# A change to a kernel

A Trainium2 kernel in Tile. Each change is traced through the code before it is run; then its result is given, and at the end why.

## The inputs

The reference program's inputs, by name, type and shape:

~~~text
x: float32 [64, 256, 256]
ctx_1024: float32 [64, 120, 256]
g_xattn: float32 [2]
g_ffn: float32 [2]
L0_xattn_Wq: float32 [1024, 256]
L0_xattn_Wk: float32 [1024, 256]
L0_xattn_Wv: float32 [1024, 256]
L0_xattn_Wo: float32 [256, 1024]
L0_xattn_bo: float32 [256]
L0_ffn_gate_w: float32 [256, 8]
L0_ffn_gate_b: float32 [8]
L0_ffn_expert_w: float32 [8, 256, 256]
L0_ffn_expert_b: float32 [8, 256]
L1_xattn_wq: float32 [256, 256]
L1_xattn_bq: float32 [256]
L1_xattn_wk: float32 [256, 256]
L1_xattn_bk: float32 [256]
L1_xattn_wv: float32 [256, 256]
L1_xattn_bv: float32 [256]
L1_xattn_wo: float32 [256, 256]
L1_xattn_bo: float32 [256]
L1_ffn_router_indices: int32 [512, 2]
L1_ffn_routing_weights: float32 [512, 8]
L1_ffn_gate_up_proj: float32 [8, 256, 512]
L1_ffn_gate_up_proj_bias: float32 [8, 512]
L1_ffn_down_proj: float32 [8, 256, 256]
L1_ffn_down_proj_bias: float32 [8, 256]
~~~

## The kernel

This version passes the check below.

~~~python
from contextlib import ExitStack
from itertools import product
import concourse.bass as bass
import concourse.tile as tile
from concourse import mybir
from concourse.masks import make_identity
from concourse._compat import with_exitstack
F32 = mybir.dt.float32
I32 = mybir.dt.int32
AF = mybir.ActivationFunctionType
ALU = mybir.AluOpType
AX = mybir.AxisListType
P = 128
D = 256
NQ = 256
NK = 120
NB = 2
NT = NB * NQ // P
TOK = NB * NQ
CTX = NB * NK
H0, D0 = 16, 64
H1, D1 = 16, 16
NC0 = H0 * D0 // P
NE = 8
VW = 2 * D1
EPS = 1e-5
THRESHOLD = 0.1
ALPHA = 1.702
LIMIT = 7.0
@with_exitstack
def kernel_body(
    ctx: ExitStack,
    tc: tile.TileContext,
    x,
    ctxT,
    g,
    wqT0,
    wkT0,
    wvT0,
    woT0,
    bo0,
    gate_w,
    gate_b,
    expert_w,
    expert_b,
    wq1,
    bq1,
    wk1,
    bk1,
    wv1,
    bv1,
    wo1,
    bo1,
    ridx,
    rw,
    gu_w,
    gu_b,
    dn_w,
    dn_b,
    out,
    n_groups,
):
    nc = tc.nc
    PSUM = bass.MemoryType.PSUM
    const = ctx.enter_context(tc.tile_pool(name="const", bufs=1))
    wp = ctx.enter_context(tc.tile_pool(name="weights", bufs=1))
    xp = ctx.enter_context(tc.tile_pool(name="x", bufs=3))
    cp = ctx.enter_context(tc.tile_pool(name="ctx", bufs=3))
    lnp = ctx.enter_context(tc.tile_pool(name="ln", bufs=2))
    xnp = ctx.enter_context(tc.tile_pool(name="xn", bufs=1))
    t4 = ctx.enter_context(tc.tile_pool(name="t4", bufs=4))
    qp = ctx.enter_context(tc.tile_pool(name="q", bufs=2))
    kp = ctx.enter_context(tc.tile_pool(name="k", bufs=2))
    vp = ctx.enter_context(tc.tile_pool(name="v", bufs=2))
    exp_f = ctx.enter_context(tc.tile_pool(name="exp_f", bufs=4))
    exp_b = ctx.enter_context(tc.tile_pool(name="exp_b", bufs=4))
    atp = ctx.enter_context(tc.tile_pool(name="attnT", bufs=8))
    aop = ctx.enter_context(tc.tile_pool(name="ao", bufs=1))
    bdp = ctx.enter_context(tc.tile_pool(name="bd", bufs=2))
    sm = ctx.enter_context(tc.tile_pool(name="small", bufs=4))
    ps_s = ctx.enter_context(tc.tile_pool(name="ps_s", bufs=2, space=PSUM))
    ps_m = ctx.enter_context(tc.tile_pool(name="ps_m", bufs=4, space=PSUM))
    def mm_psum():
        return ps_m.tile([P, 512], F32, tag="mm", name="mm")
    def t_psum():
        return ps_m.tile([P, 512], F32, tag="mm", name="tp")
    xv = x.rearrange("(b p c) d -> p b (c d)", p=P, c=NQ // P)
    ov = out.rearrange("(b p c) d -> p b (c d)", p=P, c=NQ // P)
    ctxv = ctxT.rearrange("(k p) n -> p k n", p=P)
    def load_group(gi):
        xt = xp.tile([P, NT, D], F32, tag="x", name="xt")
        nc.sync.dma_start(
            out=xt.rearrange("p (b c) d -> p b (c d)", b=NB),
            in_=xv[:, gi * NB : (gi + 1) * NB, :],
        )
        ct = cp.tile([P, 2, CTX], F32, tag="ct", name="ct")
        nc.sync.dma_start(out=ct, in_=ctxv[:, :, gi * CTX : (gi + 1) * CTX])
        return xt, ct
    first = load_group(0)
    def weight(ap, name, k):
        n = ap.shape[-1]
        t = wp.tile([P, k, n], F32, tag=name, name=name)
        nc.sync.dma_start(out=t, in_=ap.rearrange("(k p) n -> p k n", p=P))
        return t
    def rows(ap, name):
        n = ap.shape[-1]
        t = const.tile([P, n], F32, tag=name, name=name)
        nc.sync.dma_start(out=t, in_=ap.partition_broadcast(P))
        return t
    def plain(ap, name, dtype=F32):
        t = const.tile(list(ap.shape), dtype, tag=name, name=name)
        nc.sync.dma_start(out=t, in_=ap)
        return t
    ident = const.tile([P, P], F32, tag="ident", name="ident")
    make_identity(nc, ident)
    mhalf = const.tile([P, NT], F32, tag="mhalf", name="mhalf")
    nc.gpsimd.memset(mhalf, -0.5)
    wk0_s = weight(wkT0, "wk0", 2)
    wv0_s = weight(wvT0, "wv0", 2)
    wq0_s = weight(wqT0, "wq0", 2)
    g_s = rows(g, "g")
    bo0_s = rows(bo0, "bo0")
    wo0_s = weight(woT0, "wo0", NC0)
    gw_s = weight(gate_w, "gw", 2)
    gb_s = rows(gate_b, "gb")
    ew_s = wp.tile([P, 2, NE, D], F32, tag="ew", name="ew")
    for k in range(2):
        nc.sync.dma_start(
            out=ew_s[:, k], in_=expert_w[:, k * P : (k + 1) * P, :].rearrange("e p n -> p e n")
        )
    def padded(ap, name):
        t = const.tile([P, ap.shape[-1]], F32, tag=name, name=name)
        nc.gpsimd.memset(t, 0.0)
        nc.sync.dma_start(out=t[: ap.shape[0], :], in_=ap)
        return t
    eb_s = padded(expert_b, "eb")
    wT = const.tile([P, TOK], F32, tag="wT", name="wT")
    nc.gpsimd.memset(wT, 0.0)
    wq1_s = weight(wq1, "wq1", 2)
    wk1_s = weight(wk1, "wk1", 2)
    wv1_s = weight(wv1, "wv1", 2)
    wo1_s = weight(wo1, "wo1", 2)
    bq1_s = plain(bq1, "bq1")
    bk1_s = plain(bk1, "bk1")
    bv1_s = rows(bv1, "bv1")
    bo1_s = rows(bo1, "bo1")
    tg = const.tile([P, 4], F32, tag="tg", name="tg")
    nc.scalar.activation(tg, g_s, AF.Tanh)
    tg_x0, tg_x1, tg_f0, tg_f1 = (tg[:, i : i + 1] for i in range(4))
    nc.vector.tensor_scalar(bo0_s, bo0_s, tg_x0, None, ALU.mult)
    nc.vector.tensor_scalar(bo1_s, bo1_s, tg_x1, None, ALU.mult)
    hmask8 = const.tile([P, 8], F32, tag="hmask8", name="hmask8")
    nc.gpsimd.memset(hmask8, 1.0)
    nc.gpsimd.affine_select(
        out=hmask8, in_=hmask8, compare_op=ALU.is_ge, fill=0.0,
        base=0, pattern=[[-D1, 8]], channel_multiplier=1,
    )
    nc.gpsimd.affine_select(
        out=hmask8, in_=hmask8, compare_op=ALU.is_ge, fill=0.0,
        base=D1 - 1, pattern=[[D1, 8]], channel_multiplier=-1,
    )
    hmask = const.tile([P, 2], F32, tag="hmask", name="hmask")
    nc.gpsimd.tensor_tensor(hmask, hmask8[:, 0:2], hmask8[:, 2:4], ALU.add)
    nc.gpsimd.tensor_tensor(hmask, hmask, hmask8[:, 4:6], ALU.add)
    nc.gpsimd.tensor_tensor(hmask, hmask, hmask8[:, 6:8], ALU.add)
    vsp = []
    for i in range(2):
        t = const.tile([NK, NB, H1 // 2, 2 * VW], F32, tag=f"vsp{i}", name=f"vsp{i}")
        nc.gpsimd.memset(t, 0.0)
        vsp.append(t)
    def layernorm_T(xt):
        st = lnp.tile([P, NT, 6], F32, tag="st", name="st")
        mv = lnp.tile([P, NT, 2], F32, tag="mv", name="mv")
        for t in range(NT):
            nc.vector.bn_stats(out=st[:, t, :], in_=xt[:, t, :])
            nc.vector.bn_aggr(out=mv[:, t, :], in_=st[:, t, :])
        rstd = lnp.tile([P, NT], F32, tag="rstd", name="rstd")
        nc.gpsimd.tensor_scalar(rstd, mv[:, :, 1], EPS, None, ALU.add)
        nc.gpsimd.tensor_tensor(rstd, rstd, mhalf, ALU.pow)
        yield 0.5
        xn = xnp.tile([P, NT, D], F32, tag="xn", name="xn")
        for t in range(NT):
            nc.vector.tensor_scalar(
                xn[:, t, :], xt[:, t, :], mv[:, t, 0:1], rstd[:, t : t + 1],
                ALU.subtract, ALU.mult,
            )
        yield 0.5
        xnT = t4.tile([P, 2, TOK], F32, tag="t4", name="xnT")
        for k in range(2):
            tp = t_psum()
            for t in range(NT):
                nc.tensor.transpose(
                    tp[:, t * P : (t + 1) * P], xn[:, t, k * P : (k + 1) * P], ident
                )
            nc.scalar.copy(xnT[:, k, :], tp)
            yield 0.5
        return xnT
    def softmax(sp, scale, pool):
        sv = sp[:, :, : 4 * NK].rearrange("p j (c n) -> p j c n", n=NK)
        mx = sm.tile([P, 2, 4], F32, tag="mx", name="mx")
        nc.vector.tensor_reduce(mx, sv, AX.X, ALU.max)
        ex = pool.tile([P, 2, 4, NK], F32, tag="ex", name="ex")
        nc.vector.tensor_tensor(
            ex, sv, mx.unsqueeze(3).to_broadcast([P, 2, 4, NK]), ALU.subtract
        )
        nc.scalar.activation(ex, ex, AF.Exp, scale=scale)
        s = sm.tile([P, 2, 4], F32, tag="sum", name="sum")
        nc.vector.tensor_reduce(s, ex, AX.X, ALU.add)
        nc.vector.reciprocal(s, s)
        nc.gpsimd.tensor_tensor(
            ex, ex, s.unsqueeze(3).to_broadcast([P, 2, 4, NK]), ALU.mult
        )
        return ex
    def score_psum():
        return [ps_s.tile([P, 2, 512], F32, tag="sp", name="sp") for _ in range(2)]
    def transposed(blocks):
        tp = t_psum()
        for o, block in enumerate(blocks):
            nc.tensor.transpose(tp[:NK, o * P : (o + 1) * P], block, ident)
        aT = atp.tile([NK, 2, NQ], F32, tag="aT", name="aT")
        nc.scalar.copy(aT.rearrange("p j n -> p (j n)"), tp[:NK, :])
        return aT
    def project_out(xt, ts, aoT, w, n, gate):
        ps = mm_psum()
        for i in range(2):
            for c in range(n):
                nc.tensor.matmul(
                    ps[:, i * D : (i + 1) * D],
                    lhsT=aoT[:, c, i * P : (i + 1) * P],
                    rhs=w[:, c, :],
                    start=(c == 0),
                    stop=(c == n - 1),
                )
            if n > 2 and i == 0:
                yield 0.43 * n
        xs = xt[:, ts : ts + 2, :].rearrange("p t d -> p (t d)")
        nc.vector.scalar_tensor_tensor(xs, ps, gate, xs, ALU.mult, ALU.add)
        yield 0.43 * n
    def add_bias(xt, gated_bias):
        nc.gpsimd.tensor_tensor(
            xt, xt, gated_bias.unsqueeze(1).to_broadcast([P, NT, D]), ALU.add
        )
    def context0(ct):
        kT = kp.tile([P, NC0, CTX], F32, tag="kT", name="kT", bufs=1)
        for c2 in range(NC0 // 2):
            ps = mm_psum()
            for i in range(2):
                c = c2 * 2 + i
                for k in range(2):
                    nc.tensor.matmul(
                        ps[:, i * CTX : (i + 1) * CTX],
                        lhsT=wk0_s[:, k, c * P : (c + 1) * P],
                        rhs=ct[:, k, :],
                        start=(k == 0),
                        stop=(k == 1),
                    )
            nc.scalar.copy(
                kT[:, c2 * 2 : c2 * 2 + 2, :].rearrange("p c n -> p (c n)"), ps[:, : 2 * CTX]
            )
            yield 1.6
        vs = []
        for b in range(NB):
            v = vp.tile([NK, H0 * D0], F32, tag="v0", name="v0")
            for n in range(2):
                ps = mm_psum()
                for k in range(2):
                    nc.tensor.matmul(
                        ps[:NK, :],
                        lhsT=ct[:, k, b * NK : (b + 1) * NK],
                        rhs=wv0_s[:, k, n * 512 : (n + 1) * 512],
                        start=(k == 0),
                        stop=(k == 1),
                    )
                nc.scalar.copy(v[:, n * 512 : (n + 1) * 512], ps[:NK, :])
                yield 1.7
            vs.append(v)
        return kT, vs
    def attention0(xt, xnT, kT, vs):
        nch = NC0 // 2
        def queries(b, hf):
            qT = qp.tile([P, nch, NQ], F32, tag="qT", name="qT")
            for c2 in range(nch // 2):
                ps = mm_psum()
                for i in range(2):
                    c = hf * nch + c2 * 2 + i
                    for k in range(2):
                        nc.tensor.matmul(
                            ps[:, i * NQ : (i + 1) * NQ],
                            lhsT=wq0_s[:, k, c * P : (c + 1) * P],
                            rhs=xnT[:, k, b * NQ : (b + 1) * NQ],
                            start=(k == 0),
                            stop=(k == 1),
                        )
                nc.scalar.copy(
                    qT[:, c2 * 2 : c2 * 2 + 2, :].rearrange("p c n -> p (c n)"), ps
                )
                yield 1.7
            return qT
        def scores(b, hf, qT):
            sps = score_psum()
            for u in (1, 0):
                for i in range(2):
                    ci = u * 2 + i
                    for t, j in product(range(2), range(2)):
                        o = (t * 2 + i) * NK
                        r = slice(j * D0, (j + 1) * D0)
                        nc.tensor.matmul(
                            sps[u][:, j, o : o + NK],
                            lhsT=qT[r, ci, t * P : (t + 1) * P],
                            rhs=kT[r, hf * nch + ci, b * NK : (b + 1) * NK],
                            start=True,
                            stop=True,
                        )
            exs = {u: softmax(sps[u], D0**-0.5, exp_f) for u in (1, 0)}
            yield 1.8
            return exs
        def attend(b, hf, exs, aoT):
            aTs = {}
            for c in reversed(range(nch)):
                ex = exs[c // 2]
                aTs[c] = transposed(
                    [ex[:, j, t * 2 + c % 2, :] for j in range(2) for t in range(2)]
                )
                yield 0.45
            pss = [mm_psum() for _ in range(nch // 2)]
            for c in range(nch):
                for j in range(2):
                    h = 2 * (hf * nch + c) + j
                    nc.tensor.matmul(
                        pss[c // 2][j * D0 : (j + 1) * D0, c % 2 * NQ : (c % 2 + 1) * NQ],
                        lhsT=vs[b][:, h * D0 : (h + 1) * D0],
                        rhs=aTs[c][:, j, :],
                        start=True,
                        stop=True,
                    )
            for c2 in range(nch // 2):
                c = hf * nch + c2 * 2
                nc.scalar.copy(
                    aoT[:, c : c + 2, :], pss[c2].rearrange("p (i n) -> p i n", i=2)
                )
            yield 2.2
        def finish(b, hf, exs):
            yield from attend(b, hf, exs, aoT[b])
            if hf == 1:
                yield from project_out(xt, b * 2, aoT[b], wo0_s, NC0, tg_x0)
        add_bias(xt, bo0_s)
        aoT = {}
        before = None
        for b in range(NB):
            aoT[b] = aop.tile([P, NC0, NQ], F32, tag="ao0", name="ao0")
            for hf in range(2):
                qT = yield from queries(b, hf)
                exs = yield from scores(b, hf, qT)
                if before is not None:
                    yield from finish(*before)
                before = (b, hf, exs)
        yield from finish(*before)
    def add_weighted_bias(xt, w, bias):
        tp = t_psum()
        for t in range(NT):
            nc.tensor.transpose(tp[:NE, t * P : (t + 1) * P], w[:, t, :], ident)
        nc.scalar.copy(wT[:NE, :], tp[:NE, :])
        yield 0.5
        for tt in range(NT // 2):
            ps = mm_psum()
            for i in range(2):
                t = tt * 2 + i
                nc.tensor.matmul(
                    ps[:, i * D : (i + 1) * D],
                    lhsT=wT[:, t * P : (t + 1) * P],
                    rhs=bias,
                    start=True,
                    stop=True,
                )
            xs = xt[:, tt * 2 : tt * 2 + 2, :].rearrange("p t d -> p (t d)")
            nc.vector.tensor_tensor(xs, ps, xs, ALU.add)
            yield 0.9
    def ffn0(xt):
        xnT = yield from layernorm_T(xt)
        ps = mm_psum()
        for t in range(NT):
            for k in range(2):
                nc.tensor.matmul(
                    ps[:, t * NE : (t + 1) * NE],
                    lhsT=xnT[:, k, t * P : (t + 1) * P],
                    rhs=gw_s[:, k, :],
                    start=(k == 0),
                    stop=(k == 1),
                )
        full = [P, NT, NE]
        w = sm.tile(full, F32, tag="w", name="w")
        s = sm.tile([P, NT], F32, tag="ws", name="ws")
        z = sm.tile([P, NT], F32, tag="wz", name="wz")
        wide = s.unsqueeze(2).to_broadcast(full)
        nc.vector.tensor_tensor(
            w, ps[:, : NT * NE].rearrange("p (t e) -> p t e", t=NT),
            gb_s.unsqueeze(1).to_broadcast(full), ALU.add,
        )
        nc.vector.tensor_reduce(s, w, AX.X, ALU.max)
        nc.vector.tensor_tensor(w, w, wide, ALU.subtract)
        nc.scalar.activation(w, w, AF.Exp)
        yield 1.8
        nc.vector.tensor_reduce(s, w, AX.X, ALU.add)
        nc.vector.reciprocal(s, s)
        nc.vector.tensor_tensor(w, w, wide, ALU.mult)
        nc.vector.scalar_tensor_tensor(w, w, THRESHOLD, w, ALU.is_ge, ALU.mult)
        nc.vector.tensor_reduce(s, w, AX.X, ALU.add)
        nc.vector.tensor_scalar(z, s, 0.0, None, ALU.is_equal)
        nc.vector.tensor_tensor(s, s, z, ALU.add)
        nc.vector.reciprocal(s, s)
        nc.vector.tensor_tensor(w, w, wide, ALU.mult)
        nc.vector.tensor_scalar(w, w, tg_f0, None, ALU.mult)
        yield 1.0
        for t in range(NT):
            for e2 in range(NE // 2):
                ps = mm_psum()
                for k in range(2):
                    nc.tensor.matmul(
                        ps,
                        lhsT=xnT[:, k, t * P : (t + 1) * P],
                        rhs=ew_s[:, k, e2 * 2 : e2 * 2 + 2, :].rearrange("p e n -> p (e n)"),
                        start=(k == 0),
                        stop=(k == 1),
                    )
                for i in range(2):
                    e = e2 * 2 + i
                    nc.vector.scalar_tensor_tensor(
                        xt[:, t, :], ps[:, i * D : (i + 1) * D], w[:, t, e : e + 1],
                        xt[:, t, :], ALU.mult, ALU.add,
                    )
                yield 1.7
            if t == 0:
                yield from add_weighted_bias(xt, w, eb_s)
    def context1(ct, v):
        ps = mm_psum()
        for m in range(2):
            for k in range(2):
                nc.tensor.matmul(
                    ps[:, m * CTX : (m + 1) * CTX],
                    lhsT=wk1_s[:, k, m * P : (m + 1) * P],
                    rhs=ct[:, k, :],
                    start=(k == 0),
                    stop=(k == 1),
                )
        kT = kp.tile([P, 2, CTX], F32, tag="kT1", name="kT1", bufs=1)
        for m in range(2):
            nc.scalar.activation(
                kT[:, m, :], ps[:, m * CTX : (m + 1) * CTX], AF.Identity,
                bias=bk1_s[:, m : m + 1],
            )
        yield 1.6
        ps = mm_psum()
        for b in range(NB):
            for k in range(2):
                nc.tensor.matmul(
                    ps[:NK, b * D : (b + 1) * D],
                    lhsT=ct[:, k, b * NK : (b + 1) * NK],
                    rhs=wv1_s[:, k, :],
                    start=(k == 0),
                    stop=(k == 1),
                )
        pv = ps[:NK, :].rearrange("p (b r i d) -> p b r i d", b=NB, i=2, d=D1)
        bv = bv1_s[:NK, :].rearrange("p (r i d) -> p r i d", i=2, d=D1)
        for i in range(2):
            for b in range(NB):
                o = i * (VW + D1)
                nc.vector.tensor_tensor(
                    v[:, b, :, o : o + D1], pv[:, b, :, i, :], bv[:, :, i, :], ALU.add
                )
        yield 1.7
        return kT
    def attention1(xt, kT, v):
        xnT = yield from layernorm_T(xt)
        qT = t4.tile([P, 2, TOK], F32, tag="t4", name="qT1")
        for m in range(2):
            ps = mm_psum()
            for k in range(2):
                nc.tensor.matmul(
                    ps,
                    lhsT=wq1_s[:, k, m * P : (m + 1) * P],
                    rhs=xnT[:, k, :],
                    start=(k == 0),
                    stop=(k == 1),
                )
            nc.scalar.activation(qT[:, m, :], ps, AF.Identity, bias=bq1_s[:, m : m + 1])
            yield 1.7
        aoT = t4.tile([P, 2, TOK], F32, tag="t4", name="ao1")
        add_bias(xt, bo1_s)
        def scores(b, m):
            kbd = bdp.tile([P, 2, NK], F32, tag="kbd", name="kbd")
            nc.gpsimd.tensor_tensor(
                kbd,
                kT[:, m, b * NK : (b + 1) * NK].unsqueeze(1).to_broadcast([P, 2, NK]),
                hmask.unsqueeze(2).to_broadcast([P, 2, NK]),
                ALU.mult,
            )
            sps = score_psum()
            for t in range(2):
                o = b * NQ + t * P
                for r in range(4):
                    rows = slice(r * VW, (r + 1) * VW)
                    nc.tensor.matmul(
                        sps[r // 2][:, r % 2, t * 2 * NK : (t + 1) * 2 * NK],
                        lhsT=qT[rows, m, o : o + P],
                        rhs=kbd[rows].rearrange("p h n -> p (h n)"),
                        start=True,
                        stop=True,
                    )
            exs = [softmax(sp, D1**-0.5, exp_b) for sp in sps]
            yield 1.0
            return exs
        def attend(b, m, exs):
            aTs = []
            for r in range(4):
                ex = exs[r // 2]
                aTs.append(
                    transposed([ex[:, r % 2, t * 2 + i, :] for i in range(2) for t in range(2)])
                )
                yield 0.45
            ps = mm_psum()
            for i in range(2):
                for r in reversed(range(4)):
                    nc.tensor.matmul(
                        ps[r * VW : (r + 1) * VW, :NQ],
                        lhsT=v[:, b, m * 4 + r, i * VW : (i + 1) * VW],
                        rhs=aTs[r][:, i, :],
                        start=(i == 0),
                        stop=(i == 1),
                    )
            nc.scalar.copy(aoT[:, m, b * NQ : (b + 1) * NQ], ps[:, :NQ])
            yield 1.2
        def finish(b, m, exs):
            yield from attend(b, m, exs)
            if m == 1:
                yield from project_out(
                    xt, b * 2, aoT[:, :, b * NQ : (b + 1) * NQ], wo1_s, 2, tg_x1
                )
        before = None
        for b in range(NB):
            for m in range(2):
                exs = yield from scores(b, m)
                if before is not None:
                    yield from finish(*before)
                before = (b, m, exs)
        yield from finish(*before)
    def ffn1(xt):
        shape = [P, NT, NE]
        idx = sm.tile([P, NT, 2], I32, tag="idx", name="idx", bufs=1)
        rws = sm.tile(shape, F32, tag="rws", name="rws", bufs=1)
        for b in range(NB):
            tb = slice(b * NQ, (b + 1) * NQ)
            nc.sync.dma_start(
                out=idx[:, b * 2 : b * 2 + 2, :], in_=ridx[tb, :].rearrange("(p c) k -> p c k", p=P)
            )
            nc.sync.dma_start(
                out=rws[:, b * 2 : b * 2 + 2, :], in_=rw[tb, :].rearrange("(p c) e -> p c e", p=P)
            )
        gub_s = plain(gu_b, "gub")
        dnb_s = padded(dn_b, "dnb")
        lane_i = sm.tile([P, NE], I32, tag="lane_i", name="lane_i", bufs=1)
        nc.gpsimd.iota(lane_i, pattern=[[1, NE]], base=0, channel_multiplier=0)
        lane = sm.tile([P, NE], F32, tag="lane", name="lane", bufs=1)
        nc.vector.tensor_copy(lane, lane_i)
        idxf = sm.tile([P, NT, 2], F32, tag="idxf", name="idxf", bufs=1)
        nc.vector.tensor_copy(idxf, idx)
        w = sm.tile(shape, F32, tag="w1", name="w1", bufs=1)
        hit = sm.tile(shape, F32, tag="hit", name="hit", bufs=1)
        for k, o in enumerate((w, hit)):
            nc.vector.tensor_tensor(
                o, lane.unsqueeze(1).to_broadcast(shape),
                idxf[:, :, k : k + 1].to_broadcast(shape), ALU.is_equal,
            )
        nc.vector.tensor_tensor(w, w, hit, ALU.add)
        nc.vector.tensor_tensor(w, w, rws, ALU.mult)
        nc.vector.tensor_scalar(w, w, tg_f1, None, ALU.mult)
        xnT = yield from layernorm_T(xt)
        yield from add_weighted_bias(xt, w, dnb_s)
        for e in range(NE):
            gu = exp_b.tile([P, 2, 2, D], F32, tag="ex", name="gu")
            nc.sync.dma_start(out=gu, in_=gu_w[e].rearrange("(k p) s n -> p k s n", p=P))
            dn = cp.tile([P, 2, D], F32, tag="ct", name="dn")
            nc.sync.dma_start(out=dn, in_=dn_w[e].rearrange("(k p) n -> p k n", p=P))
            hT = t4.tile([P, 2, TOK], F32, tag="t4", name="hT")
            for m in range(2):
                pss = []
                for s in range(2):
                    ps = mm_psum()
                    for k in range(2):
                        nc.tensor.matmul(
                            ps,
                            lhsT=gu[:, k, s, m * P : (m + 1) * P],
                            rhs=xnT[:, k, :],
                            start=(k == 0),
                            stop=(k == 1),
                        )
                    pss.append(ps)
                gate = atp.tile([P, TOK], F32, tag="aT", name="gate")
                up = atp.tile([P, TOK], F32, tag="aT", name="up")
                sig = atp.tile([P, TOK], F32, tag="aT", name="sig")
                nc.vector.tensor_scalar(
                    gate, pss[0], gub_s[:, e, 0, m : m + 1], LIMIT, ALU.add, ALU.min
                )
                nc.vector.tensor_scalar(
                    up, pss[1], gub_s[:, e, 1, m : m + 1], LIMIT, ALU.add, ALU.min
                )
                nc.vector.tensor_scalar(up, up, -LIMIT, 1.0, ALU.max, ALU.add)
                nc.scalar.activation(sig, gate, AF.Sigmoid, scale=ALPHA)
                nc.vector.tensor_tensor(gate, gate, sig, ALU.mult)
                nc.vector.tensor_tensor(hT[:, m, :], up, gate, ALU.mult)
                yield 3.4
            for tt in range(NT // 2):
                ps = mm_psum()
                for i in range(2):
                    t = tt * 2 + i
                    for m in range(2):
                        nc.tensor.matmul(
                            ps[:, i * D : (i + 1) * D],
                            lhsT=hT[:, m, t * P : (t + 1) * P],
                            rhs=dn[:, m, :],
                            start=(m == 0),
                            stop=(m == 1),
                        )
                for i in range(2):
                    t = tt * 2 + i
                    nc.vector.scalar_tensor_tensor(
                        xt[:, t, :], ps[:, i * D : (i + 1) * D], w[:, t, e : e + 1],
                        xt[:, t, :], ALU.mult, ALU.add,
                    )
                yield 1.7
    def front(xt, ct):
        xnT = yield from layernorm_T(xt)
        kT, vs = yield from context0(ct)
        yield from attention0(xt, xnT, kT, vs)
    def back(gi, xt, ct):
        kT = yield from context1(ct, vsp[gi % 2])
        yield from ffn0(xt)
        yield from attention1(xt, kT, vsp[gi % 2])
        if gi == 0:
            yield from ffn1(xt)
        nc.sync.dma_start(
            out=ov[:, gi * NB : (gi + 1) * NB, :],
            in_=xt.rearrange("p (b c) d -> p b (c d)", b=NB),
        )
    def together(*stages):
        live = [[0.0, i, g, total] for i, (g, total) in enumerate(stages)]
        while live:
            s = min(live)
            try:
                s[0] += next(s[2]) / s[3]
            except StopIteration:
                live.remove(s)
    FRONT, BACK, FIRST = 66.0, 63.0, 105.0
    loaded = {0: first}
    for gi in range(n_groups + 1):
        stages = []
        if gi + 1 < n_groups:
            loaded[gi + 1] = load_group(gi + 1)
        if gi > 0:
            stages.append((back(gi - 1, *loaded.pop(gi - 1)), FIRST if gi == 1 else BACK))
        if gi < n_groups:
            stages.append((front(*loaded[gi]), FRONT))
        together(*stages)
def _laid_out(i):
    import numpy as np
    c = np.ascontiguousarray
    a = {k: np.asarray(v) for k, v in i.items()}
    def columns(v):
        return c(v.reshape(-1, P).T)
    gu = a["L1_ffn_gate_up_proj"]
    gub = a["L1_ffn_gate_up_proj_bias"]
    return {
        "x": c(a["x"].reshape(-1, D)),
        "ctxT": c(a["ctx_1024"].reshape(-1, D).T),
        "g": np.concatenate([a["g_xattn"], a["g_ffn"]]),
        "wqT0": c(a["L0_xattn_Wq"].T),
        "wkT0": c(a["L0_xattn_Wk"].T),
        "wvT0": c(a["L0_xattn_Wv"].T),
        "woT0": c(a["L0_xattn_Wo"].T),
        "bo0": c(a["L0_xattn_bo"]),
        "gate_w": c(a["L0_ffn_gate_w"]),
        "gate_b": c(a["L0_ffn_gate_b"]),
        "expert_w": c(a["L0_ffn_expert_w"]),
        "expert_b": c(a["L0_ffn_expert_b"]),
        "wq1": c(a["L1_xattn_wq"]),
        "bq1": columns(a["L1_xattn_bq"]),
        "wk1": c(a["L1_xattn_wk"]),
        "bk1": columns(a["L1_xattn_bk"]),
        "wv1": c(a["L1_xattn_wv"]),
        "bv1": c(a["L1_xattn_bv"]),
        "wo1": c(a["L1_xattn_wo"]),
        "bo1": c(a["L1_xattn_bo"]),
        "ridx": c(a["L1_ffn_router_indices"]),
        "rw": c(a["L1_ffn_routing_weights"]),
        "gu_w": c(gu.reshape(NE, D, D, 2).transpose(0, 1, 3, 2)),
        "gu_b": c(gub.reshape(NE, 2, P, 2).transpose(2, 0, 3, 1)),
        "dn_w": c(a["L1_ffn_down_proj"]),
        "dn_b": c(a["L1_ffn_down_proj_bias"]),
    }
def _program(arrays, n_tokens, n_groups):
    import concourse.bacc as bacc
    nc = bacc.Bacc("TRN2", target_bir_lowering=False, num_devices=1)
    args = [
        nc.dram_tensor(f"in_{k}", v.shape, mybir.dt.from_np(v.dtype), kind="ExternalInput").ap()
        for k, v in arrays.items()
    ]
    args.append(nc.dram_tensor("out_x", (n_tokens, D), F32, kind="ExternalOutput").ap())
    with tile.TileContext(nc) as tc:
        kernel_body(tc, *args, n_groups=n_groups)
    return nc
def kernel(**inputs):
    from concourse.bass_utils import run_bass_kernel_spmd
    arrays = _laid_out(inputs)
    n = arrays["x"].shape[0]
    nc = _program(arrays, n, n // TOK)
    r = run_bass_kernel_spmd(nc, [{f"in_{k}": v for k, v in arrays.items()}], core_ids=[0])
    return r.results[0]["out_x"].reshape(n // NQ, NQ, D)
~~~

## The check

Each version is built for the chip and then run in the instruction-level simulator with its race detector on. The run must end, and the outputs must be finite and agree with the reference within bounds. A version can fail by a data race, a semaphore race, a deadlock, NaN or inf, wrong values, a read of memory that it has not written, or a refusal by the build. The simulator fills memory that was never written with NaN and refuses most reads of bytes that still belong to an earlier tile. Tile gives a tile its slot at its first write; tiles of one tag take their slots in the order in which the code first writes them, while other ready work may be reordered; a deadlock over slots is found when the kernel is built. The race detector takes semaphore waits and drains, with what follows from them, as order. Queue order serves between TensorE's matmuls and transposes, except in the row-tile case below; on another engine it does not order a compute instruction's write after an earlier compute instruction's read, whatever the distance. It also counts as data races, when nothing orders them, two engines on one PSUM bank and 32-partition quadrant, reads included; two matmuls from different row tiles of one tiling mode into one bank and quadrant; and two Pool instructions in which different Q7 cores both read or both write the same 16 partitions, the cores being counted from each operand's start partition. A wait on an engine's compute instruction covers its earlier compute instructions. Most reads of SBUF or PSUM bytes last written under another tensor's name are refused, padding included.

## Change 1, to the kernel above

~~~diff
--- before.py
+++ after.py
@@ -23,6 +23,7 @@
 NC0 = H0 * D0 // P
 NE = 8
 VW = 2 * D1
+EW = 32
 EPS = 1e-5
 THRESHOLD = 0.1
 ALPHA = 1.702
@@ -64,11 +65,11 @@
     PSUM = bass.MemoryType.PSUM
     const = ctx.enter_context(tc.tile_pool(name="const", bufs=1))
     wp = ctx.enter_context(tc.tile_pool(name="weights", bufs=1))
-    xp = ctx.enter_context(tc.tile_pool(name="x", bufs=3))
-    cp = ctx.enter_context(tc.tile_pool(name="ctx", bufs=3))
+    xp = ctx.enter_context(tc.tile_pool(name="x", bufs=4))
+    cp = ctx.enter_context(tc.tile_pool(name="ctx", bufs=4))
     lnp = ctx.enter_context(tc.tile_pool(name="ln", bufs=2))
     xnp = ctx.enter_context(tc.tile_pool(name="xn", bufs=1))
-    t4 = ctx.enter_context(tc.tile_pool(name="t4", bufs=4))
+    t4 = ctx.enter_context(tc.tile_pool(name="t4", bufs=5))
     qp = ctx.enter_context(tc.tile_pool(name="q", bufs=2))
     kp = ctx.enter_context(tc.tile_pool(name="k", bufs=2))
     vp = ctx.enter_context(tc.tile_pool(name="v", bufs=2))
@@ -96,7 +97,9 @@
         ct = cp.tile([P, 2, CTX], F32, tag="ct", name="ct")
         nc.sync.dma_start(out=ct, in_=ctxv[:, :, gi * CTX : (gi + 1) * CTX])
         return xt, ct
-    first = load_group(0)
+    order = list(range(1, n_groups))
+    order.insert(max(len(order) - 2, 0), 0)
+    first = load_group(order[0])
     def weight(ap, name, k):
         n = ap.shape[-1]
         t = wp.tile([P, k, n], F32, tag=name, name=name)
@@ -121,21 +124,27 @@
     g_s = rows(g, "g")
     bo0_s = rows(bo0, "bo0")
     wo0_s = weight(woT0, "wo0", NC0)
-    gw_s = weight(gate_w, "gw", 2)
-    gb_s = rows(gate_b, "gb")
+    gw_s = wp.tile([P, 2, EW], F32, tag="gw", name="gw")
+    nc.gpsimd.memset(gw_s, 0.0)
+    nc.sync.dma_start(out=gw_s[:, :, :NE], in_=gate_w.rearrange("(k p) n -> p k n", p=P))
+    gb_s = const.tile([P, 1], F32, tag="gb", name="gb")
+    nc.gpsimd.memset(gb_s, 0.0)
+    for t in range(NT):
+        nc.sync.dma_start(out=gb_s[t * EW : t * EW + NE, :], in_=gate_b)
     ew_s = wp.tile([P, 2, NE, D], F32, tag="ew", name="ew")
     for k in range(2):
         nc.sync.dma_start(
             out=ew_s[:, k], in_=expert_w[:, k * P : (k + 1) * P, :].rearrange("e p n -> p e n")
         )
-    def padded(ap, name):
-        t = const.tile([P, ap.shape[-1]], F32, tag=name, name=name)
+    def strips(ap, name):
+        t = const.tile([P, 2, D], F32, tag=name, name=name)
         nc.gpsimd.memset(t, 0.0)
-        nc.sync.dma_start(out=t[: ap.shape[0], :], in_=ap)
-        return t
-    eb_s = padded(expert_b, "eb")
-    wT = const.tile([P, TOK], F32, tag="wT", name="wT")
-    nc.gpsimd.memset(wT, 0.0)
+        for i in range(NT):
+            nc.sync.dma_start(out=t[i * EW : i * EW + NE, i % 2, :], in_=ap)
+        return t.rearrange("p i d -> p (i d)")
+    eb_s = strips(expert_b, "eb")
+    w_s = const.tile([P, NT, EW], F32, tag="w_s", name="w_s")
+    nc.gpsimd.memset(w_s, 0.0)
     wq1_s = weight(wq1, "wq1", 2)
     wk1_s = weight(wk1, "wk1", 2)
     wv1_s = weight(wv1, "wv1", 2)
@@ -357,47 +366,43 @@
         yield from finish(*before)
     def add_weighted_bias(xt, w, bias):
         tp = t_psum()
-        for t in range(NT):
-            nc.tensor.transpose(tp[:NE, t * P : (t + 1) * P], w[:, t, :], ident)
-        nc.scalar.copy(wT[:NE, :], tp[:NE, :])
-        yield 0.5
-        for tt in range(NT // 2):
-            ps = mm_psum()
-            for i in range(2):
-                t = tt * 2 + i
-                nc.tensor.matmul(
-                    ps[:, i * D : (i + 1) * D],
-                    lhsT=wT[:, t * P : (t + 1) * P],
-                    rhs=bias,
-                    start=True,
-                    stop=True,
-                )
-            xs = xt[:, tt * 2 : tt * 2 + 2, :].rearrange("p t d -> p (t d)")
-            nc.vector.tensor_tensor(xs, ps, xs, ALU.add)
-            yield 0.9
+        nc.tensor.transpose(tp[:, :P], w.rearrange("p t e -> p (t e)"), ident)
+        wT = lnp.tile([P, P], F32, tag="wT", name="wT")
+        nc.scalar.copy(wT, tp[:, :P])
+        yield 0.2
+        pss = [mm_psum() for _ in range(2)]
+        for h in range(2):
+            r = slice(h * 2 * EW, (h + 1) * 2 * EW)
+            nc.tensor.matmul(pss[h], lhsT=wT[r, :], rhs=bias[r, :], start=True, stop=True)
+        for h in range(2):
+            xs = xt[:, h * 2 : h * 2 + 2, :].rearrange("p t d -> p (t d)")
+            nc.vector.tensor_tensor(xs, pss[h], xs, ALU.add)
+        yield 1.2
     def ffn0(xt):
         xnT = yield from layernorm_T(xt)
         ps = mm_psum()
-        for t in range(NT):
-            for k in range(2):
+        for k in range(2):
+            for t in range(NT):
                 nc.tensor.matmul(
-                    ps[:, t * NE : (t + 1) * NE],
-                    lhsT=xnT[:, k, t * P : (t + 1) * P],
-                    rhs=gw_s[:, k, :],
+                    ps[t * EW : (t + 1) * EW, :P],
+                    lhsT=gw_s[:, k, :],
+                    rhs=xnT[:, k, t * P : (t + 1) * P],
                     start=(k == 0),
                     stop=(k == 1),
                 )
+        lg = lnp.tile([P, P], F32, tag="lg", name="lg")
+        nc.scalar.activation(lg, ps[:, :P], AF.Identity, bias=gb_s)
+        yield 0.6
+        tp = t_psum()
+        nc.tensor.transpose(tp[:, :P], lg, ident)
+        logits = tp[:, :P].rearrange("p (t e) -> p t e", t=NT)[:, :, :NE]
         full = [P, NT, NE]
-        w = sm.tile(full, F32, tag="w", name="w")
+        w = w_s[:, :, :NE]
         s = sm.tile([P, NT], F32, tag="ws", name="ws")
         z = sm.tile([P, NT], F32, tag="wz", name="wz")
         wide = s.unsqueeze(2).to_broadcast(full)
-        nc.vector.tensor_tensor(
-            w, ps[:, : NT * NE].rearrange("p (t e) -> p t e", t=NT),
-            gb_s.unsqueeze(1).to_broadcast(full), ALU.add,
-        )
-        nc.vector.tensor_reduce(s, w, AX.X, ALU.max)
-        nc.vector.tensor_tensor(w, w, wide, ALU.subtract)
+        nc.vector.tensor_reduce(s, logits, AX.X, ALU.max)
+        nc.vector.tensor_tensor(w, logits, wide, ALU.subtract)
         nc.scalar.activation(w, w, AF.Exp)
         yield 1.8
         nc.vector.tensor_reduce(s, w, AX.X, ALU.add)
@@ -430,7 +435,7 @@
                     )
                 yield 1.7
             if t == 0:
-                yield from add_weighted_bias(xt, w, eb_s)
+                yield from add_weighted_bias(xt, w_s, eb_s)
     def context1(ct, v):
         ps = mm_psum()
         for m in range(2):
@@ -556,14 +561,16 @@
                 out=rws[:, b * 2 : b * 2 + 2, :], in_=rw[tb, :].rearrange("(p c) e -> p c e", p=P)
             )
         gub_s = plain(gu_b, "gub")
-        dnb_s = padded(dn_b, "dnb")
+        dnb_s = strips(dn_b, "dnb")
         lane_i = sm.tile([P, NE], I32, tag="lane_i", name="lane_i", bufs=1)
         nc.gpsimd.iota(lane_i, pattern=[[1, NE]], base=0, channel_multiplier=0)
         lane = sm.tile([P, NE], F32, tag="lane", name="lane", bufs=1)
         nc.vector.tensor_copy(lane, lane_i)
         idxf = sm.tile([P, NT, 2], F32, tag="idxf", name="idxf", bufs=1)
         nc.vector.tensor_copy(idxf, idx)
-        w = sm.tile(shape, F32, tag="w1", name="w1", bufs=1)
+        w_r = sm.tile([P, NT, EW], F32, tag="w1", name="w1", bufs=1)
+        nc.gpsimd.memset(w_r, 0.0)
+        w = w_r[:, :, :NE]
         hit = sm.tile(shape, F32, tag="hit", name="hit", bufs=1)
         for k, o in enumerate((w, hit)):
             nc.vector.tensor_tensor(
@@ -574,13 +581,13 @@
         nc.vector.tensor_tensor(w, w, rws, ALU.mult)
         nc.vector.tensor_scalar(w, w, tg_f1, None, ALU.mult)
         xnT = yield from layernorm_T(xt)
-        yield from add_weighted_bias(xt, w, dnb_s)
+        yield from add_weighted_bias(xt, w_r, dnb_s)
         for e in range(NE):
-            gu = exp_b.tile([P, 2, 2, D], F32, tag="ex", name="gu")
+            gu = exp_f.tile([P, 2, 2, D], F32, tag="ex", name="gu")
             nc.sync.dma_start(out=gu, in_=gu_w[e].rearrange("(k p) s n -> p k s n", p=P))
             dn = cp.tile([P, 2, D], F32, tag="ct", name="dn")
             nc.sync.dma_start(out=dn, in_=dn_w[e].rearrange("(k p) n -> p k n", p=P))
-            hT = t4.tile([P, 2, TOK], F32, tag="t4", name="hT")
+            hT = qp.tile([P, 2, TOK], F32, tag="qT", name="hT")
             for m in range(2):
                 pss = []
                 for s in range(2):
@@ -594,19 +601,21 @@
                             stop=(k == 1),
                         )
                     pss.append(ps)
-                gate = atp.tile([P, TOK], F32, tag="aT", name="gate")
-                up = atp.tile([P, TOK], F32, tag="aT", name="up")
+                glu = vp.tile([P, 2, TOK], F32, tag="v0", name="glu")
                 sig = atp.tile([P, TOK], F32, tag="aT", name="sig")
+                gate, up = glu[:, 0, :], glu[:, 1, :]
                 nc.vector.tensor_scalar(
                     gate, pss[0], gub_s[:, e, 0, m : m + 1], LIMIT, ALU.add, ALU.min
                 )
                 nc.vector.tensor_scalar(
                     up, pss[1], gub_s[:, e, 1, m : m + 1], LIMIT, ALU.add, ALU.min
                 )
-                nc.vector.tensor_scalar(up, up, -LIMIT, 1.0, ALU.max, ALU.add)
-                nc.scalar.activation(sig, gate, AF.Sigmoid, scale=ALPHA)
-                nc.vector.tensor_tensor(gate, gate, sig, ALU.mult)
-                nc.vector.tensor_tensor(hT[:, m, :], up, gate, ALU.mult)
+                nc.scalar.activation(sig, gate, AF.Exp, scale=-ALPHA)
+                nc.gpsimd.tensor_scalar(up, up, -LIMIT, 1.0, ALU.max, ALU.add)
+                nc.gpsimd.tensor_tensor(up, up, gate, ALU.mult)
+                nc.vector.tensor_scalar(sig, sig, 1.0, None, ALU.add)
+                nc.vector.reciprocal(sig, sig)
+                nc.vector.tensor_tensor(hT[:, m, :], up, sig, ALU.mult)
                 yield 3.4
             for tt in range(NT // 2):
                 ps = mm_psum()
@@ -627,38 +636,55 @@
                         xt[:, t, :], ALU.mult, ALU.add,
                     )
                 yield 1.7
-    def front(xt, ct):
-        xnT = yield from layernorm_T(xt)
-        kT, vs = yield from context0(ct)
+    def front(turn, xt, ct):
+        if turn == 0:
+            xnT = yield from layernorm_T(xt)
+            kT, vs = yield from context0(ct)
+        else:
+            kT, vs = yield from context0(ct)
+            xnT = yield from layernorm_T(xt)
         yield from attention0(xt, xnT, kT, vs)
-    def back(gi, xt, ct):
-        kT = yield from context1(ct, vsp[gi % 2])
-        yield from ffn0(xt)
-        yield from attention1(xt, kT, vsp[gi % 2])
-        if gi == 0:
-            yield from ffn1(xt)
+    def back(turn, gi, xt, ct):
+        kT = yield from context1(ct, vsp[turn % 2])
+        yield from attention1(xt, kT, vsp[turn % 2])
+        if gi != 0:
+            store(gi, xt)
+    def routed(gi, xt):
+        yield from ffn1(xt)
+        store(gi, xt)
+    def store(gi, xt):
         nc.sync.dma_start(
             out=ov[:, gi * NB : (gi + 1) * NB, :],
             in_=xt.rearrange("p (b c) d -> p b (c d)", b=NB),
         )
     def together(*stages):
-        live = [[0.0, i, g, total] for i, (g, total) in enumerate(stages)]
+        live = [[0.0, i, *stage] for i, stage in enumerate(stages)]
         while live:
             s = min(live)
             try:
                 s[0] += next(s[2]) / s[3]
+                if s[4] and s[0] >= 1.0:
+                    live.remove(s)
             except StopIteration:
                 live.remove(s)
-    FRONT, BACK, FIRST = 66.0, 63.0, 105.0
-    loaded = {0: first}
-    for gi in range(n_groups + 1):
+    FRONT, MIDDLE, BACK = 66.0, 33.0, 27.0
+    ROUTED = (28.0, 56.0)
+    loaded = [first]
+    for turn in range(n_groups + 2):
         stages = []
-        if gi + 1 < n_groups:
-            loaded[gi + 1] = load_group(gi + 1)
-        if gi > 0:
-            stages.append((back(gi - 1, *loaded.pop(gi - 1)), FIRST if gi == 1 else BACK))
-        if gi < n_groups:
-            stages.append((front(*loaded[gi]), FRONT))
+        if turn + 1 < n_groups:
+            loaded.append(load_group(order[turn + 1]))
+        if turn > 1:
+            stages.append((back(turn, order[turn - 2], *loaded[turn - 2]), BACK, False))
+        if 0 < turn <= n_groups:
+            stages.append((ffn0(loaded[turn - 1][0]), MIDDLE, False))
+        if turn < n_groups:
+            stages.append((front(turn, *loaded[turn]), FRONT, False))
+        if turn == n_groups:
+            rest = routed(0, loaded[order.index(0)][0])
+        if turn >= n_groups:
+            last = turn > n_groups
+            stages.append((rest, ROUTED[last], not last))
         together(*stages)
 def _laid_out(i):
     import numpy as np
~~~

### Trace

1. The diff, hunk by hunk.
 - `EW = 32`; the pools `x` 3→4, `ctx` 3→4 and `t4` 4→5.
 - `order` places group 0 third from last; `first` loads `order[0]`.
 - `gw_s` is [P,2,32], zeroed, with 8 columns loaded; `gb_s` is [P,1], loaded at partitions 0/32/64/96.
 - `strips` replaces `padded`; the constant `w_s` replaces the constant `wT`.
 - `add_weighted_bias`: one transpose, an `lnp` tile `wT`, two K=64 matmuls.
 - `ffn0`: gate matmuls into four column tiles, `lg`, a transpose back, softmax from PSUM into `w_s`.
 - `ffn1`: `w_r`; `gu` moves to `exp_f`, `hT` to tag `qT`, gate/up to tag `v0`; sigmoid becomes Exp plus reciprocal; some work moves to Pool.
 - `front`/`back`/`routed`/`store`, `together` and the turn loop become three pipelined stages, with `routed` split over the last two turns.

2. SBUF space, in bytes per partition, small tiles padded to 32.
 - Before: const 16256, weights 57408, x 12288, ctx 6144, ln 320, xn 4096, t4 16384, q 8192, k 9600, v 8192, exp_f 15360, exp_b 16384, attnT 16384, ao 8192, bd 1920, small 1536. The sum is 198656.
 - Change: x +4096, ctx +2048, t4 +4096, gw +192, eb and dnb +2048, const wT −2048, w_s +512, lnp `wT` and `lg` +2048, small −512+384, exp_f +1024, exp_b −1024. That is +12864, giving 211520.
 - About 208 KiB is about 212,800, so about 1,300 bytes remain. The Trainium skill's SBUF page gives about 208 KiB usable; the total fits, narrowly. PSUM is unchanged at 4+4 banks.

3. Gate matmuls. `ps[t * EW : (t + 1) * EW, :P]` with K=128, M=32 puts each t in its own quadrant of one bank. With k outermost, four groups are open in one bank. Does a later start clear another group's bits? The Trainium skill's PSUM page gives the zero region as bank × written quadrants, so the groups are independent. They are column tiles, not row tiles, so sharing the bank is allowed. All 128 partitions are written before `lg` is read.

4. `gb_s[t * EW : t * EW + NE, :]` is [8,1] and `in_=gate_b` is [8]. The counts agree and the ranks do not. Whether the builder compares ranks is not printed, so this stays a small open risk of a refusal.

5. Bias. `wT` row 32t+e holds w[p,t,e]. For half h the rows 64h..64h+63 meet `bias`, nonzero only in column block t%2, so `pss[h]` is right for tiles 2h and 2h+1. The two row tiles (0 and 64) write different `mm` tiles, hence different banks. The zero padding columns of `w_s` and `w_r` come from the memsets. Values close.

6. Expert arithmetic. `sig` = exp(−αg), +1, reciprocal gives the sigmoid; `up` is clipped at −7, plus 1, times gate, all in SBUF, so Pool is legal. Pool's `up` operations cover the same partitions per core. `hT` is up·gate·sigmoid. Values close.

7. Group lifetimes. With n=8, `order` is [1,2,3,4,5,0,6,7]. Group 0 has index n−3 and its `back` runs in turn n−1, so `rest`, starting in turn n, follows it. x: the load at turn T reuses index T−3, stored in turn T−1. t4: a middle turn has front 1, ffn0 1 and attention1 at most 2 live; turn n has rest 1 in place of front. Five suffice.

8. `dn` against `ct` (4 slots). In turn n, experts 0..2 start; `rest` pauses after 3.4+20.4+6.8=30.6 ≥ 28, that is, within expert 2. Expert 3's `dn` is written in turn n+1. There, back reaches 1.6/27=.0593 and rest goes .0304, .0607; back at .0593 runs the second `ct` use before rest's expert 3. The last `ct` is freed in time.

9. `xn` has a single slot, `bufs=1`, and `layernorm_T` holds it over yields: written after the first yield, read by `nc.tensor.transpose` in k=0 and k=1. Can two layernorms overlap? Middle turn, by progress at the start of each step:
 - ffn0 (33): xn write .0152, k0 .0303, k1 .0455.
 - back (27): context1 takes 3.3, so stats .1222, xn .1407, k0 .1593, k1 .1778.
 - front (66): context0 takes 13.2, so stats .2, xn .2076, k0 .2152, k1 .2227.
 The intervals are disjoint. Turn 0 has one layernorm; turn 1 has ffn0 and front, also disjoint. Turn n+1 has only back's, since rest is past its own.

10. Turn n: the stages are back (27), ffn0 (33), rest (`ROUTED[False]` = 28). `routed` enters `ffn1`, which yields nothing before `layernorm_T`. Steps in order of minimum:
 - at 0: back → .0593; ffn0 stats → .01515; rest stats → .01786.
 - ffn0 at .01515: writes xn A → .0303.
 - rest at .01786: writes xn B → .0357.
 - ffn0 at .0303: k0, `tp` A0 from tag `mm` → .0455.
 - rest at .0357: k0, `tp` B0 from tag `mm` → .0536.
 - ffn0 at .0455: k1, `tp` A1 from tag `mm` → .0606.
 - rest at .0536: k1, `tp` B1.

11. Does reordering resolve this? xn B needs the only slot, free once A's last transposes, those into A1, have run. A1 is an `mm` tile first written after B0 in the code, and tiles of a tag are first written in code order. B0 is written by a transpose that reads xn B. So xn B waits for A1, A1 waits for B0 and B0 waits for xn B. Four `mm` slots do not help, because the obstacle is order, not count. No other path frees the slot.

12. Did the earlier kernel meet this? There front's xn ran .0076 to .0227 of 66, while back's ffn0 began after 3.3/63=.052, or 3.3/105=.031 in turn 1. They never interleaved, so the cycle is new. It exists for every n, because turn n always has both ffn0 and rest.

13. Weighing: the slot cycle among xn and `mm` in turn n is fixed by the code order and does not depend on timing; the build should find it. The rank of `gate_b` and the tight space are only possible refusals. Values and PSUM banks closed. The forecast is a deadlock over slots at build.

Verdict before the run: it deadlocks (chance of passing: 5 in 100).

### Result

The version deadlocked.

~~~text
DeadlockException: Deadlock detected!
Tile dn_30867 (needed by I-30868, InstDMACopy from kernel.py::589) is waiting for a slot of tag 'ct' of pool 'ctx' (bufs=4); all of that tag's slots are held by ct_27363, ct_28329, dn_30391, dn_30632.
Tile gu_31073 (needed by I-31074, InstDMACopy from kernel.py::587) is waiting for a slot of tag 'ex' of pool 'exp_f' (bufs=4); all of that tag's slots are held by gu_30389, gu_30630, gu_30865, gu_30986.
Tile xn_30321 (needed by I-30322, InstTensorScalarPtr from kernel.py::192) is waiting for a slot of tag 'xn' (without tag= or offset=, a tile's tag is its name) of pool 'xn' (bufs=1); all of that tag's slots are held by xn_30316.
Tile kbd_30651 (needed by I-30652, InstTensorTensor from kernel.py::496) is waiting for a slot of tag 'kbd' (without tag= or offset=, a tile's tag is its name) of pool 'bd' (bufs=2); all of that tag's slots are held by kbd_30498, kbd_30528.
If the tiles on a line above must be live at the same time, raise bufs= for their tag or give some of them another tag.
  line 740, in kernel: nc = _program(arrays, n, n // TOK)
  line 733, in _program: with tile.TileContext(nc) as tc:
~~~

## Trying a fix

Steps 10 and 11 found it: in turn n `ffn0` and `rest` interleave their layernorms. The message's xn_30321, waiting while xn_30316 holds the only `xn` slot, is rest's tile. The `ct`, `ex` and `kbd` lines likely queue behind it. Normalising and both transpose groups need one step.

~~~diff
--- before.py
+++ after.py
@@ -194,5 +194,4 @@
                 ALU.subtract, ALU.mult,
             )
-        yield 0.5
         xnT = t4.tile([P, 2, TOK], F32, tag="t4", name="xnT")
         for k in range(2):
@@ -203,5 +202,5 @@
                 )
             nc.scalar.copy(xnT[:, k, :], tp)
-            yield 0.5
+        yield 1.5
         return xnT
     def softmax(sp, scale, pool):
~~~

No other stage can now write `xn` or an `mm` tile between a layernorm's first `xn` write and its last transpose, so one slot suffices in every turn. The yields still total 2.0, so later steps keep their places. Space stays at 211520, whereas a second `xn` slot would need 4096 of the about 1,300 left. `t4` stays within its five slots, and two statistics sets fit `lnp`. The remaining risk is a race or wrong value that the deadlock hid. Chance of passing: 86 in 100.

The patched version passed the check.

The run confirms that the patched version builds and passes the check; it was not run on a chip. The patch cures the fault, giving up only the interleaving of other stages' code between a layernorm's first `xn` write and its last transpose. The cause's "need one step" is too strong: a second `xn` slot would also let A0, B0, A1, B1 run, if 4096 bytes were found. By the same rule, it would also do to keep the yield after the normalising and put only the two transpose groups in one step: A0 and A1 would then both come before B0 in code order. The latter was not run.

## Why change 1 failed

The check's rule decides the case: tiles of one tag are first written in code order, so no later `mm` tile can pass a blocked one, however many slots that tag has. Before the change, all of back's layernorms ran one after another in one generator, and front's was over before back's first began. A single `xn` slot was therefore enough.

On a chip. The build stops while the instructions are being ordered, so no program exists and nothing reaches a chip.

The trace in hindsight. The forecast was right. Steps 10 and 11 decided it, and they hold. Recounted: .5/33=.0152 and .5/28=.0179 give the stated interleaving; 3.3/27=.1222 and 13.2/66=.2 keep the middle turn disjoint; 198656+12864=211520 leaves about 1,300; 3.4+20.4+6.8=30.6. Step 12's "never interleaved" holds: .0227 against .031 and .052. Step 4's doubt over `in_=gate_b` is settled: the exception is raised from line 733, `with tile.TileContext(nc) as tc:`, after the kernel's body had been traced, and the patched version, which keeps the call, passed. That pass also bears out that the space fits and that steps 5 and 6 expected right values. Step 7 takes n=8 where `x` and `TOK` give 32, but the finding does not need it.

To carry over. When a change makes generators run side by side that hold tiles of a shared tag across yields, with fewer slots than holders, work out their yield order and check whether the second holder's reader fills a tile of another shared tag that comes, in code order, before the tile the first holder still has to fill.
